# A change to a kernel

A Trainium2 kernel in raw Bass. Each change is traced through the code before it is run; then its result is given, and at the end why.

## The inputs

From the reference program:

~~~python
kernel_name = 'mk_sandwich_d2_jaxref_r8_311a29'
~~~

The reference program's inputs, by name, type and shape:

~~~text
L0_attn_x: float32 [1, 1024, 512]
L0_attn_Wq: float32 [512, 512]
L0_attn_Wkv: float32 [512, 256]
L0_attn_Wo: float32 [512, 512]
L0_attn_bo: float32 [512]
L0_ffn_gate_t: int32 [1792, 512]
L0_ffn_up_t: int32 [1792, 512]
L0_ffn_down_t: int32 [512, 1792]
L0_ffn_gate_s: float32 [1792]
L0_ffn_up_s: float32 [1792]
L0_ffn_down_s: float32 [512]
L1_ffn_gate_w: float32 [1376, 512]
L1_ffn_up_w: float32 [1376, 512]
L1_ffn_down_w: float32 [512, 1376]
L1_ffn_gate_a: float32 [16, 512]
L1_ffn_gate_b: float32 [1376, 16]
L1_ffn_up_a: float32 [16, 512]
L1_ffn_up_b: float32 [1376, 16]
L1_ffn_down_a: float32 [16, 1376]
L1_ffn_down_b: float32 [512, 16]
~~~

## The kernel

This version passes the check below. Parts that the changes do not touch are left out, as marked.

~~~python
from contextlib import ExitStack
import concourse.bass as bass
from concourse import mybir
P = 128
T, D = 1024, 512
NT, ND = T // P, D // P
H, G, HD = 32, 8, 16
REP = H // G
TERMS = ((0, 0), (0, 1), (1, 0), (1, 1), (0, 2), (2, 0))
QROWS = HD * len(TERMS)
MROWS = 3
RING = 3
# ... lines 13 to 16 left out
FF0, FF1, RANK = 1792, 1376, 16
N0, N1 = FF0 // P, -(-FF1 // P)
TAIL = FF1 - (N1 - 1) * P
FF1P = N1 * P
LAGS = D // 2 + 1
TOPK = 6
# ... lines 23 to 28 stand in the diff
def row_tile(pos):
    return NT - 1 - (pos - LEAD) % NT
def unit(pos, h, c):
    before = sum(REP * len(chunks(row_tile(i))) for i in range(pos))
# ... lines 33 to 39 left out
class Chain:
    def __init__(self, engine, sem, base=0):
        self.engine, self.sem, self.n = engine, sem, base
    def later(self, instruction):
        self.n = self.n + 1
        instruction.then_inc(self.sem, 1)
    def settle(self):
        self.engine.wait_ge(self.sem, self.n)
    def __call__(self, instruction):
        self.later(instruction)
        self.settle()
def build(nc, x_in, Wq, Wkv, Wo, bo, gate_t, up_t, down_t, gate_s, up_s, down_s,
          gate_w, up_w, down_w, gate_a, gate_b, up_a, up_b, down_a, down_b, dft, power, inverse, out):
    with ExitStack() as ctx:
        def sb(name, shape, dt=F32):
            return ctx.enter_context(nc.sbuf_tensor(name, shape, dt))
        def sem(name):
            return ctx.enter_context(nc.semaphore(name))
# ... lines 58 to 60 left out
        arena = sb("arena", [P, int(ARENA * 256)])
        def room(kib, shape, dt=F32):
            n = 1
            for k in shape:
                n *= k
            words = -(-n * (4 if dt in (F32, I32) else 2) // 4)
            start = int(kib * 256)
            assert start + words <= ARENA * 256
            v = arena[:, start:start + words]
            v = v if dt == F32 else v.bitcast(dt)
            names = "abcd"[:len(shape)]
            if len(shape) > 1:
                v = v.rearrange("p (" + " ".join(names) + ") -> p " + " ".join(names),
                                **{names[i]: shape[i] for i in range(len(shape))})
            return v
# ... lines 76 to 78 left out
        w0g = room(37, [ND, FF0], F16)
        w0u = room(51, [ND, FF0], F16)
        w0d = room(65, [N0, D], BF16)
# ... lines 82 to 94 left out
        wkv = room(88, [ND, 2 * G * HD])
        wk = room(92, [ND, P])
        xnt = room(96, [ND, T])
# ... lines 98 to 110 stand in the diff
        w1g = room(80, [2, ND, FF1], F16)
        w1u = room(101.5, [2, ND, FF1], F16)
        xt = room(123, [2, 2, ND, CH], F16)
        y = room(139, [SUB, D])
        corr = [room(113.75, [SUB, D + 2]), room(59, [SUB, D + 2])]
        u_sb = room(147, [2, CH])
        wspec = room(152, [ND, CH])
        sqp = room(160, [2, ND, CH], F16)
        wt = room(168, [2, ND, CH], F16)
        nat = room(180.25, [SUB, 2, D], F16)
        hid = room(188.25, [2, 2, CH], F16)
# ... lines 122 to 143 left out
        ps = ctx.enter_context(nc.psum_tensor("ps", [P, 8, 512], F32))
        def s_bank(g, u):
            if isinstance(g, int) and EARLY_UNITS <= UNITS * g + u < AHEAD_UNITS:
                return ps[:, (UNITS * g + u) % 4, :]
            return ps[:, u % 2, :]
        st_bank = lambda n: ps[:, 2 + 2 * (n % 2):4 + 2 * (n % 2), :]
        o_bank = ps[:, 6:8, :]
# ... lines 151 to 170 left out
        def rsqrt(link, n):
            v, r = var[:, 0:n], rstd[:, 0:n]
            link(nc.vector.tensor_scalar(r.bitcast(I32), v.bitcast(I32), -0.5, float(0x5F3759DF), ALU.mult, ALU.add))
            for _ in range(3):
# ... lines 175 to 177 left out
                link(nc.vector.scalar_tensor_tensor(out=r, in0=nw[:, 1, 0:n], scalar=1.5, in1=r,
                                                    op0=ALU.add, op1=ALU.mult))
        XS, WS, TS = 2.0 ** 10, 2.0 ** 8, 2.0 ** 10
        EXPONENT = 0x7F800000
        y_ready, y_free = sem("y_ready"), sem("y_free")
# ... lines 183 to 195 left out
        prep_stored = [sem("prep_stored0"), sem("prep_stored1")]
        exps_ready, pw_stored, pw_loaded = sem("exps_ready"), sem("pw_stored"), sem("pw_loaded")
        prep_chain = sem("prep_chain")
# ... lines 199 to 205 stand in the diff
            sem("f_ready"), sem("f_taken"), sem("sq_ready"), sem("sqh_ready"), sem("sqp_ready"), sem("c_ready"))
        top_ready, e_ready = sem("top_ready"), sem("e_ready")
        wf_ready, wf_taken, prod_ready, prodh_ready, prodp_ready = (
            sem("wf_ready"), sem("wf_taken"), sem("prod_ready"), sem("prodh_ready"), sem("prodp_ready"))
        f1_ready = sem("f1_ready")
        x_done, pick_done = sem("x_done"), sem("pick_done")
        w16_d = [dram("w0g_d", [FF0, D], F16), dram("w0u_d", [FF0, D], F16), dram("w0d_d", [D, FF0], BF16)]
        lora_d = dram("lora_d", [2, FF1, D])
        lorad_d = dram("lorad_d", [D, FF1])
        w1n_d = dram("w1n_d", [4, FF1, D], F16)
        w1dn_d = dram("w1dn_d", [2, D, FF1P], F16)
# ... lines 217 to 219 left out
        sc0 = sb("sc0", [P, 4, N0])
        ex0 = sb("ex0", [P, 4, N0])
# ... lines 222 to 231 left out
        rsum = sb("rsum", [P, 8])
# ... lines 233 to 235 left out
        NA = 2 * D + FF1
# ... lines 237 to 241 left out
        lora_bt = room(63, [NB, P], BF16)
        lora_b = room(69.5, [NB, RANK])
        lora_bres = room(71.25, [NB, RANK])
# ... lines 245 to 251 stand in the diff
                return 4 + i
            n = 2 * N0 + AT1.get(stage, 0) if c else N0 + AT0.get(stage, N0)
            return (2 * (n % 2) + i) % 4
        def height(m, n):
            return TAIL if m < 2 and n == N1 - 1 else P
        def sp_early(sp):
# ... lines 258 to 263 stand in the diff
                sp.dma_start(lora_b[:, m * N1:(m + 1) * N1 - 1, :], b[0:full, :].rearrange("(n p) r -> p n r", p=P)).then_inc(lora_in, 16)
                sp.dma_start(lora_b[0:TAIL, (m + 1) * N1 - 1, :], b[full:FF1, :]).then_inc(lora_in, 16)
            sp.dma_start(lora_b[:, 2 * N1:NB, :], down_b.rearrange("(n p) r -> p n r", p=P)).then_inc(lora_in, 16)
            for at, a in zip(A_AT, (gate_a, up_a, down_a)):
                sp.dma_start(lora_a[0:RANK, at:at + a.shape[1]], a).then_inc(lora_in, 16)
        def sp_lora_stack(sp):
            sp.wait_ge(lora_split, 1)
            sp.dma_start_transpose(lora_bt[:, :, :], lora_bs.rearrange("p n c -> p (n c)")).then_inc(lora_stacked, 16)
            for t, (_, piece) in enumerate(TERMS):
                sp.dma_start(lora_at[RANK * t:RANK * (t + 1), :], lora_ap[0:RANK, piece, :]).then_inc(lora_stacked, 16)
        def lora_tile(w, m, n, j):
            if m < 2:
                return w[m][n * P:n * P + height(m, n), :]
            return w[2][n * P:(n + 1) * P, j * (FF1 // 4):(j + 1) * (FF1 // 4)]
# ... lines 278 to 280 left out
        def transposes(sp, use, dst):
            for i in range(SUB):
                sp.wait_ge(nat_ready, SUB * use + i + 1)
                sp.dma_start_transpose(dst.rearrange("p i c n -> p (i c) n")[:, :, i * P:(i + 1) * P],
                                       nat[:, i, :, :].rearrange("p i d -> p (i d)")).then_inc(tr_done[use], 16)
# ... lines 286 to 290 left out
        def down_load(sp, o):
            if o > 0:
                sp.wait_ge(pd_used, o)
            sp.dma_start(prep_dp, lorad_d[o * P:(o + 1) * P, :]).then_inc(pd_loaded, 16)
# ... lines 295 to 297 left out
        def sp_rest(sp):
# ... lines 299 to 301 left out
            for c in range(2):
                transposes(sp, c, xt[:, c])
            sp.wait_ge(y_free, 4 * 2)
# ... lines 305 to 311 left out
            prep_store(sp, N1 - 2, 1, P)
            prep_store(sp, N1 - 1, 0, TAIL)
# ... lines 314 to 321 stand in the diff
            for o in range(2):
                down_load(sp, o + 1)
                down_store(sp, o)
            transposes(sp, 3, wt)
# ... lines 326 to 333 stand in the diff
                sp.wait_ge(pd_stored[b], 16 * ND // 2)
            sp.wait_ge(prep_stored[0], 16 * (N1 // 2 + 1))
# ... lines 336 to 341 left out
            transposes(sp, 4, xt[:, 1])
            sp.wait_ge(gu_ready, 2 * N0)
            for piece in range(2):
                sp.dma_start_transpose(w1d[:, piece], w1dn_d[piece]).then_inc(w1_loaded[2], 16)
            transposes(sp, 5, xt[:, 0])
            sp.wait_ge(y_free, 4 * 5)
            sp.wait_ge(drow_stored, 16)
            sp.dma_start(row_b[:, :], drow_d.rearrange("(a d) -> a d", a=1).broadcast_to([P, D])).then_inc(drow_loaded, 16)
            transposes(sp, 6, wt)
            transposes(sp, 7, xt[:, 1])
            for c in range(2):
                sp.wait_ge(x_done, c + 1)
                sp.dma_start(out[0].rearrange("(t p) d -> p t d", p=P)[:, SUB * c:SUB * (c + 1), :],
                             x[:, SUB * c:SUB * (c + 1), :]).then_inc(out_done, 16)
# ... lines 356 to 364 stand in the diff
                link.settle()
                for i in range(SUB):
                    link.later(nc.vector.bn_aggr(mv[:, i, :], stats[:, i, :]))
                link.settle()
                link(nc.vector.tensor_scalar(var[:, 0:SUB], mv[:, 0:SUB, 1], LN_EPS, None, ALU.add))
                rsqrt(link, SUB)
            moments()
            for i in range(SUB):
                link.later(nc.vector.tensor_scalar(y[:, i, :], y[:, i, :], mv[:, i, 0:1], rstd[:, i:i + 1],
                                                   ALU.subtract, ALU.mult))
            link.settle()
            if use is None:
                nc.vector.tensor_tensor(xc, xc, y, ALU.add).then_inc(x_done, 1)
                dve.wait_ge(x_done, c + 1)
                return
            link(nc.vector.tensor_tensor(xc, xc, y, ALU.add))
            for i in range(SUB):
                link.later(nc.vector.bn_stats(stats[:, i, :], xc[:, i, :]))
            moments()
            link(nc.vector.tensor_scalar(rstd[:, 0:SUB], rstd[:, 0:SUB], XS, None, ALU.mult))
            for i in range(SUB):
# ... lines 386 to 392 stand in the diff
            for i in range(SUB):
                link.later(nc.vector.tensor_copy(nat[:, i, 0, :], v[:, i, :]))
            link.settle()
            for i in range(SUB):
                nc.vector.tensor_tensor(nat[:, i, 1, :], v[:, i, :], nat[:, i, 0, :], ALU.subtract).then_inc(nat_ready, 1)
            dve.wait_ge(nat_ready, SUB * (use + 1))
        def exponent(link, to, of, least):
            link(nc.vector.tensor_scalar(to.bitcast(I32), of.bitcast(I32), EXPONENT, None, ALU.bitwise_and))
            link(nc.vector.tensor_scalar(to, to, least, None, ALU.max))
        def inverse_of(link, to, of, shift):
            link(nc.vector.tensor_scalar(to.bitcast(I32), of.bitcast(I32), -1.0, float((254 + shift) << 23), ALU.mult, ALU.add))
        def lora_pieces(dve, link):
# ... lines 405 to 409 left out
            link.later(nc.vector.tensor_copy(p[:, :, slots[0][0], :], b))
            link(nc.vector.tensor_copy(ap[0], a))
            link.later(nc.vector.tensor_tensor(r, b, p[:, :, slots[0][0], :], ALU.subtract))
            link(nc.vector.tensor_tensor(ar, a, ap[0], ALU.subtract))
            link.later(nc.vector.tensor_copy(p[:, :, slots[1][0], :], r))
            link(nc.vector.tensor_copy(ap[1], ar))
            link.later(nc.vector.tensor_tensor(p[:, :, slots[2][0], :], r, p[:, :, slots[1][0], :], ALU.subtract))
            for piece in range(2):
                for t in slots[piece][1:]:
                    link.later(nc.vector.tensor_copy(p[:, :, t, :], p[:, :, slots[piece][0], :]))
            link.settle()
            nc.vector.tensor_tensor(ap[2], ar, ap[1], ALU.subtract).then_inc(lora_split, 1)
        def scales0(dve, link):
# ... lines 423 to 434 left out
            for ht in range(N0):
                nc.vector.tensor_scalar(w0d[:, ht, :], w0d[:, ht, :], ex0[:, 0, ht:ht + 1], None, ALU.mult).then_inc(scales0_ready, 1)
        def prepare_hidden(dve, link):
            link(nc.vector.memset(e1[:, :, :], 1.0))
            def tile(ht, b, h, use):
                chain = Chain(dve, prep_chain, PREP_LINKS * ht)
                p, e = prep_p[0:h, b, :, :], e1[0:h, :, bass.ds(ht, 1)]
                dve.wait_ge(prep_loaded[b], 16 * (use + 1))
# ... lines 443 to 445 left out
                if not isinstance(use, int) or use > 0:
                    dve.wait_ge(prep_stored[b], 16 * use)
# ... lines 448 to 450 left out
                for m in range(2):
                    nc.vector.scalar_tensor_tensor(out=prep_n[0:h, b, 2 * m + 1, :], in0=p[:, m, :], scalar=ie1[0:h, m, :],
                                                   in1=prep_n[0:h, b, 2 * m, :], op0=ALU.mult, op1=ALU.subtract).then_inc(prep_done, 1)
# ... lines 454 to 466 left out
        def prepare_down(dve, link, tiles):
            for o in tiles:
                dn = prep_dn[o % 2]
                if o < 2:
                    link(nc.vector.memset(dn[:, :, FF1:FF1P], 0.0))
                dve.wait_ge(pw_loaded, 16)
                dve.wait_ge(pd_loaded, 16 * (o + 1))
                nc.vector.tensor_tensor(prep_de[:, :], prep_dp, prep_pw[:, :], ALU.mult).then_inc(pd_used, 1)
                dve.wait_ge(pd_used, o + 1)
                scaled_pieces(dve, link, prep_de[:, :], f1[:, o:o + 1], ie1[:, 0, :], dn[:, 0, 0:FF1], dn[:, 1, 0:FF1], pd_done,
# ... lines 477 to 480 left out
        def scaled_pieces(dve, link, v, e, ie, high, low, done, stored):
# ... lines 482 to 486 left out
            link(nc.vector.tensor_scalar(high, v, ie, None, ALU.mult))
            nc.vector.scalar_tensor_tensor(out=low, in0=v, scalar=ie, in1=high, op0=ALU.mult, op1=ALU.subtract).then_inc(done, 1)
        def correlations(dve, link, c, i):
            dve.wait_ge(c_ready, SUB * c + i + 1)
            cr, p = corr[c][:, i, :], ps[:, bank("correlate", c, i), :]
            link(nc.vector.tensor_scalar(cr[:, 0:LAGS], p[:, 0:LAGS], 2.0 ** -14, None, ALU.mult))
            nc.vector.tensor_scalar(cr[:, LAGS:D], p[:, D - LAGS:0:-1], 2.0 ** -14, None, ALU.mult).then_inc(y_free, 1)
            dve.wait_ge(y_free, SUB * (3, 6)[c] + i + 1)
        def top_lags(dve, link, c, i):
            n = SUB * c + i
            cr = corr[c][:, i, :]
# ... lines 498 to 507 left out
            dve.wait_ge(pick_done, n + 1)
        def softmax_sums(dve, link, c):
# ... lines 510 to 516 stand in the diff
            half = ND // 2
            for j in range(half):
                a, b = spec[c][:, j, :], spec[c][:, half + j, :]
                al, be = wspec[:, j, :], wspec[:, half + j, :]
                t = y
                link.later(nc.vector.tensor_tensor(t[:, 0, :], a, al, ALU.mult))
                link.later(nc.vector.tensor_tensor(t[:, 1, :], b, be, ALU.mult))
                link.later(nc.vector.tensor_tensor(t[:, 2, :], a, be, ALU.mult))
                link.later(nc.vector.tensor_tensor(t[:, 3, :], b, al, ALU.mult))
                link.settle()
                if j == 0:
                    nc.vector.scalar_tensor_tensor(out=prod[c][2 * j], in0=t[:, 1, :], scalar=notdc[:, 0:1], in1=t[:, 0, :],
                                                   op0=ALU.mult, op1=ALU.add).then_inc(prod_ready, 1)
                    link(nc.vector.tensor_tensor(prod[c][2 * j + 1], t[:, 2, :], t[:, 3, :], ALU.subtract))
                    nc.vector.tensor_copy(prod[c][1][0:1, :], t[0:1, 1, :]).then_inc(prod_ready, 1)
                else:
                    nc.vector.tensor_tensor(prod[c][2 * j], t[:, 0, :], t[:, 1, :], ALU.add).then_inc(prod_ready, 1)
                    nc.vector.tensor_tensor(prod[c][2 * j + 1], t[:, 2, :], t[:, 3, :], ALU.subtract).then_inc(prod_ready, 1)
                dve.wait_ge(prod_ready, 4 * c + 2 * j + 2)
        prod = [[sq[c][:, 0, :], sq[c][:, 1, :], spec[c][:, 0, :], spec[c][:, ND // 2, :]] for c in range(2)]
        def dve_rest(dve):
# ... lines 538 to 540 left out
            def add_bias(i):
                return nc.vector.tensor_tensor(y[:, i, :], ps[:, 4 + i, :], row_b[:, :], ALU.add)
            def by_row_scale(i):
                return nc.vector.tensor_tensor(y[:, i, :], ps[:, 4 + i, :], row_b[:, :], ALU.mult)
            for c in range(2):
                norm_add(dve, link, c, c, c, add_bias, c)
            prepare_hidden(dve, link)
            dve.wait_ge(rows_loaded, 32)
            norm_add(dve, link, 2, 2, 0, by_row_scale, 2)
# ... lines 550 to 552 left out
            def weights(c, use):
                link(nc.vector.memset(corr[c][:, :, D:D + 2], SENT))
                for i in range(SUB):
# ... lines 556 to 567 stand in the diff
            norm_add(dve, link, 3, 4, 1, by_row_scale, 4)
            rolled(0, 5, 5)
            weights(1, 6)
# ... lines 571 to 573 left out
            for c in range(2):
                norm_add(dve, link, 6 + c, 8 + c, c, by_row_scale, None)
# ... lines 576 to 586 left out
        def lora_take(act, k):
            m, n, _ = lora_jobs[k]
            h, w = (height(m, n), D) if m < 2 else (P, FF1 // 4)
# ... lines 590 to 592 left out
            nc.scalar.copy(lora_out[0:h, k % 4, 0:w], ps[0:h, lora_bank(k), 0:w]).then_inc(lora_taken, 1)
# ... lines 594 to 600 left out
        def spectrum(act, c, ft):
            k = 4 * c + ft
            act.wait_ge(f_ready, k + 1)
            nc.scalar.activation(spec[c][:, ft, :], ps[:, bank("rows", c, ft), :], ACT.Copy, scale=1.0 / (XS * TS)).then_inc(f_taken, 1)
            if k >= 2:
                act.wait_ge(sqp_ready, k - 1)
            nc.scalar.activation(sq[c][:, k % 2, :], ps[:, bank("rows", c, ft), :], ACT.Square, scale=1.0 / (4 * XS * TS)).then_inc(sq_ready, 1)
            if c:
                act.wait_ge(y_ready, 5 * SUB)
            act.wait_ge(sq_ready, k + 1)
            nc.scalar.copy(sqp[:, 0, ft, :], sq[c][:, k % 2, :]).then_inc(sqh_ready, 1)
        def lag_terms(act, c, i):
# ... lines 613 to 619 left out
            nc.scalar.activation(expc[:, i % 2, :], corr[c][:, i, 0:D], ACT.Exp, bias=ntop[:, 0:1]).then_inc(e_ready, 1)
        act_chain = sem("act_chain")
        def act_rest(act):
            act.wait_ge(scales0_ready, 1)
            act_ffn(act, 0, N0, lambda ht: sc0[:, 2, ht], lambda ht: sc0[:, 3, ht], P, 0, 2)
            def rows_spectrum(c):
                for ft in range(ND):
                    spectrum(act, c, ft)
            def first_spectrum():
                act.wait_ge(prep_stored[0], 16 * (N1 // 2 + 1))
# ... lines 630 to 642 stand in the diff
                act.wait_ge(wf_ready, 4 * c + ft + 1)
# ... lines 644 to 649 stand in the diff
                act.wait_ge(prod_ready, 4 * c + k + 1)
                ft = (k // 2) + 2 * (k % 2)
                nc.scalar.copy(sqp[:, 0, ft, :], prod[c][k]).then_inc(prodh_ready, 1)
# ... lines 653 to 666 left out
        def act_ffn(act, base, tiles, gate_scale, up_scale, tail, before, q, inserts={}):
            def tile(ht, h, first):
# ... lines 669 to 674 left out
                nc.scalar.activation(sg[0:h, b, :], ps[0:h, 2 * b, :], ACT.Silu, scale=gsc[0:h, :]).then_inc(sg_ready, 1)
                nc.scalar.activation(u_sb[0:h, b, :], ps[0:h, 2 * b + 1, :], ACT.Copy, scale=usc[0:h, :]).then_inc(gu_free, 1)
            def high(ht, h, first):
# ... lines 678 to 681 left out
                elif before:
                    act.wait_ge(y_ready, SUB * q)
                nc.scalar.copy(hid[0:h, 0, n % 2, :], hs[0:h, n % 2, :]).then_inc(hi_ready, 1)
            def steps(ht):
                tile(ht, P, False)
                high(ht - 1, P, False)
# ... lines 688 to 691 left out
            high(0, P, True)
# ... lines 693 to 698 left out
        def pool_lora(pool):
            for k, (m, n, j) in enumerate(lora_jobs):
# ... lines 701 to 703 left out
                nc.gpsimd.tensor_tensor(lora_out[0:h, k % 4, 0:w], lora_out[0:h, k % 4, 0:w], lora_w[0:h, k % 4, 0:w],
                                        ALU.add).then_inc(lora_added, 1)
# ... lines 706 to 712 left out
        def power_low(pool, c):
            for ft in range(ND):
                pool.wait_ge(sqh_ready, 4 * c + ft + 1)
                nc.gpsimd.tensor_tensor(sqp[:, 1, ft, :], sq[c][:, ft % 2, :], sqp[:, 0, ft, :], ALU.subtract).then_inc(sqp_ready, 1)
        def product_low(pool, c):
            for k in range(4):
                pool.wait_ge(prodh_ready, 4 * c + k + 1)
                ft = (k // 2) + 2 * (k % 2)
                nc.gpsimd.tensor_tensor(sqp[:, 1, ft, :], prod[c][k], sqp[:, 0, ft, :], ALU.subtract).then_inc(prodp_ready, 1)
        def pool_ffn(pool, base, tiles, tail, inserts={}):
            def product(ht, h, first):
                n = base + ht
                pool.wait_ge(gu_free, n + 1)
                pool.wait_ge(sg_ready, n + 1)
                if not first or base > 0:
                    pool.wait_ge(hid_ready, n - 1)
                    pool.wait_ge(hi_ready, n - 1)
                nc.gpsimd.tensor_tensor(hs[0:h, n % 2, :], sg[0:h, n % 2, :], u_sb[0:h, n % 2, :], ALU.mult).then_inc(hs_ready, 1)
            def low(ht, h, first):
                n = base + ht
                pool.wait_ge(hi_ready, n + 1)
                nc.gpsimd.tensor_tensor(hid[0:h, 1, n % 2, :], hs[0:h, n % 2, :], hid[0:h, 0, n % 2, :], ALU.subtract).then_inc(hid_ready, 1)
# ... lines 735 to 737 left out
            product(2, P, False)
            low(1, P, True)
            def steps(ht):
                product(ht, P, False)
                low(ht - 1, P, False)
            all_tiles(pool, tiles, steps, inserts, 3)
            product(tiles - 1, tail, False)
            low(tiles - 2, P, False)
            low(tiles - 1, tail, False)
        TWO = ((0, 0), (0, 1))
        THREE = ((0, 0), (0, 1), (1, 0))
        def lora_job(pe, k, m, n, j):
# ... lines 750 to 754 left out
            h, w = (height(m, n), D) if m < 2 else (P, FF1 // 4)
            nc.tensor.matmul(ps[0:h, lora_bank(k), 0:w], lora_bt[0:QROWS, m * N1 + n, 0:h],
                             lora_at[0:QROWS, A_AT[m] + j * w:A_AT[m] + (j + 1) * w], start=True, stop=True).then_inc(lora_ready, 1)
        def pe_rest(pe):
# ... lines 759 to 761 left out
            def out_rows(c, i, chunks_of_ctx):
                for kt in chunks_of_ctx:
                    last = nc.tensor.matmul(ps[:, 4 + i, :], ctxt[:, kt, (SUB * c + i) * P:(SUB * c + i + 1) * P], wo[:, kt, :],
                                            start=kt == 0, stop=kt == ND - 1)
                return last
# ... lines 767 to 771 left out
            for i in range(SUB):
                out_rows(0, i, [ND - 1]).then_inc(y_ready, 1)
            for i in range(SUB):
                pe.wait_ge(y_free, i + 1)
                out_rows(1, i, range(ND)).then_inc(y_ready, 1)
            for i in range(3):
                pe.wait_ge(w0_loaded[i], 16)
            pe.wait_ge(scales0_ready, N0)
# ... lines 780 to 791 stand in the diff
                    free(i)
                    product(pe, ps[:, bank("correlate", c, i), 0:LAGS], lambda w, kt: sqp[:, w, kt, i * P:(i + 1) * P],
                            lambda r, kt: pow_sb[:, r, kt, :], c_ready)
            def weight_spectra(c, free):
# ... lines 796 to 809 stand in the diff
                    def free(i, ht=ht):
                        if i % 2 == 0:
                            banks_free(base + ht - 1 + i // 2)
                    def before(stage=stage, free=free, taken=taken, n=n):
                        stage(c, free)
                        pe.wait_ge(taken, n - 2)
                    run.setdefault(ht, []).append(before)
                    run.setdefault(ht + 1, []).insert(0, lambda taken=taken, n=n: pe.wait_ge(taken, n))
                return {ht: lambda fs=fs: [f() for f in fs] for ht, fs in run.items()}
# ... lines 819 to 848 stand in the diff
                if not first or base > 0:
                    pe.wait_ge(gu_free, n - 1)
                    pe.wait_ge(sg_ready, n - 1)
                for o, w in ((0, gate), (1, up)):
                    for kt in range(ND):
                        for t in terms:
                            last = nc.tensor.matmul(ps[0:h, 2 * (n % 2) + o, :], w(t[0])[:, kt, bass.ds(ht * P, h)],
                                                    xt[:, c, t[1], kt, :], start=(kt, t) == (0, terms[0]),
                                                    stop=(kt, t) == (ND - 1, terms[-1]))
                last.then_inc(gu_ready, 1)
            def out_of(ht, h, first, last_tile):
                n = base + ht
                pe.wait_ge(hid_ready, n + 1)
                for i in range(SUB):
                    if first:
                        pe.wait_ge(y_free, SUB * (k - 1) + i + 1)
                    for t in down_terms:
                        last = nc.tensor.matmul(ps[:, 4 + i, :], hid[0:h, t[0], n % 2, i * P:(i + 1) * P], down(t[1])[0:h, ht, :],
                                                start=first and t == down_terms[0], stop=last_tile and t == down_terms[-1])
                    if last_tile:
                        last.then_inc(y_ready, 1)
                if not last_tile:
                    last.then_inc(down_done, 1)
# ... lines 872 to 923 left out
        def ctx_store(sp, g, upper, stored=None):
# ... lines 925 to 928 left out
        def sp_group(sp, g, shape, upper=0, w0=None):
# ... lines 930 to 964 left out
        def row_max(dve, g, pos, first):
            qt = row_tile(pos)
            for h in range(REP):
                for c, (k0, k1, diagonal) in enumerate(chunks(qt)):
# ... lines 969 to 971 left out
                    if diagonal:
                        to = mx[:, h, qt:qt + 1] if c == 0 else mx2[:, h, qt - NT // 2:qt - NT // 2 + 1]
# ... lines 974 to 978 left out
                        nc.vector.tensor_tensor_reduce(
                            out=junk[:, h, 0:w], in0=s_bank(g, u)[:, 0:w], in1=strip[:, D - w:D], scale=1.0, scalar=3.0 * NEG,
                            op0=ALU.add, op1=ALU.max, accum_out=to).then_inc(s_taken, 1)
# ... lines 982 to 984 left out
        def max_pieces(dve, g):
            dve.wait_ge(s_taken, UNITS * (g + 1))
            n = Chain(dve, max_chain, 4 * g)
            half = NT // 2
# ... lines 989 to 996 left out
            nc.vector.tensor_tensor(p3[:, 2], mr[:, :, :], p3[:, 1], ALU.subtract).then_inc(m3_ready, 1)
# ... lines 998 to 1009 left out
        def dve_group(dve, g, shape):
            for kt in range(NT):
                to = ahead(g, kt, shape)
# ... lines 1013 to 1023 left out
        def act_group(act, g, shape):
            for kt in range(NT):
                for h in range(REP):
# ... lines 1027 to 1030 left out
                    nc.scalar.activation(probs[:, kt % 2, h, kt * P:T],
                                         st_bank(h).rearrange("p b n -> p (b n)")[:, kt * P:T],
                                         ACT.Exp, scale=HD ** -0.5).then_inc(p_ready, 1)
# ... lines 1034 to 1050 left out
        def scores_t(pe, g, kt, h, b, shape):
# ... lines 1052 to 1055 left out
            last = nc.tensor.matmul(st_bank(h)[:, b, q0 - b * 512:512], kt6[0:QROWS + MROWS, g, kt * P:(kt + 1) * P],
                                    qt6[0:QROWS + MROWS, g % RING, h, q0:q1], start=True, stop=True)
            if b == 1:
                last.then_inc(st_ready, 1)
        def row_ranges(kt):
            return [(max(q, kt * P), q + 2 * P) for q in range(T - 2 * P, kt * P - 2 * P, -2 * P)]
        def weighted(pe, g, kt, i, shape):
# ... lines 1063 to 1072 left out
            for h in range(REP):
                last = nc.tensor.matmul(o_bank[32 * h:32 * h + 32, b, q0 - b * 512:q1 - b * 512], vcur[:, kt, :],
                                        probs[:, kt % 2, h, q0:q1], start=kt == 0 and q1 % 512 == 0, stop=(kt + 1) * P == (b + 1) * 512,
                                        tile_position=(0, 32 * h))
            if last_range:
                last.then_inc(pv_done, 1)
        def pe_group(pe, g, shape):
            pe.wait_ge(m_loaded, 16 * (g + 1))
            for kt in range(NT):
                to = ahead(g, kt, shape)
                halves = 2 if kt < NT // 2 else 1
                for slot in range(REP * halves):
                    h, half = divmod(slot, halves)
                    if to:
                        scores(pe, *to, h, half, False)
                    scores_t(pe, g, kt, h, half if halves == 2 else 1, shape)
# ... lines 1089 to 1096 left out
        def _(sp):
            for half in range(2):
                sp.dma_start(x[:, 4 * half:4 * half + 4, :], x_in[0].rearrange("(t p) d -> p t d", p=P)[:, 4 * half:4 * half + 4, :]).then_inc(x_loaded[half], 16)
            sp.dma_start(wkv, Wkv.rearrange("(c p) n -> p c n", p=P)).then_inc(wkv_loaded, 16)
            sp.dma_start(wq, Wq.rearrange("(c p) n -> p c n", p=P)).then_inc(wq_loaded, 16)
            for upper in range(2):
                half = slice(upper * D // 2, (upper + 1) * D // 2)
                sp.dma_start(wo[upper * P // 2:(upper + 1) * P // 2, :, :],
                             Wo[half, :].rearrange("(c p) n -> p c n", p=P // 2)).then_inc(wo_loaded, 16)
# ... lines 1106 to 1108 left out
            for j in range(1 + ND):
# ... lines 1110 to 1113 left out
                if j == 0:
                    sp.wait_ge(pieces_stored[0], 48)
                    for s, (_, kp) in enumerate(TERMS):
# ... lines 1117 to 1123 left out
            sp.wait_ge(pieces_stored[1], 48 * 2)
            sp_early(sp)
            load_q(sp, 1)
# ... lines 1127 to 1132 stand in the diff
            sp_group(sp, G - 2, G - 2, 1, 2)
            sp_group(sp, G - 1, G - 1, 1)
            for hop in range(4):
# ... lines 1136 to 1163 left out
        def _(dve):
            link = Chain(dve, dve_chain)
            link.later(nc.vector.memset(m3[:, :], 0.0))
# ... lines 1167 to 1170 left out
            for t in range(NT):
                if t == 4:
                    dve.wait_ge(x_loaded[1], 16)
                link.later(nc.vector.bn_stats(stats[:, t, :], x[:, t, :]))
# ... lines 1175 to 1180 left out
            for t in range(NT):
                nc.vector.tensor_scalar(xn[:, t, :], x[:, t, :], mv[:, t, 0:1], rstd[:, t:t + 1],
                                        ALU.subtract, ALU.mult).then_inc(xn_ready, 1)
            lora_pieces(dve, link)
            for j in range(1 + ND):
# ... lines 1186 to 1190 left out
                nc.vector.tensor_tensor(res[:, b, :], ps[:, 2 + 2 * b:4 + 2 * b, :].rearrange("p b n -> p (b n)"), pc[0][:, b, :],
                                        ALU.subtract).then_inc(res_ready, 1)
                dve.wait_ge(res_ready, j + 1)
                link(nc.vector.tensor_copy(pc[1][:, b, :], res[:, b, :]))
                nc.vector.tensor_tensor(pc[2][:, b, :], res[:, b, :], pc[1][:, b, :], ALU.subtract).then_inc(pieces_ready, 1)
# ... lines 1196 to 1204 left out
        def _(act):
# ... lines 1206 to 1208 left out
            for t in range(NT):
                act.wait_ge(xnt_psum, t + 1)
                nc.scalar.copy(xnt[:, :, t * P:(t + 1) * P],
                               ps[:, t, :].rearrange("p (c q) -> p c q", c=ND)).then_inc(xnt_ready, 1)
            for j in range(1 + ND):
# ... lines 1214 to 1220 left out
                nc.scalar.copy(pc[0][:, b, :], ps[:, 2 + 2 * b:4 + 2 * b, :].rearrange("p b n -> p (b n)")).then_inc(piece0, 1)
                if j == 0:
                    act.wait_ge(v_psum, 1)
                    nc.scalar.copy(vall[:, :, :, :].rearrange("p t g d -> p (t g d)"),
                                   ps[:, 6:8, :].rearrange("p b n -> p (b n)")).then_inc(v_ready, 1)
# ... lines 1226 to 1236 left out
        def _(pe):
            pe.wait_ge(ident_ready, 1)
            for t in range(NT):
                pe.wait_ge(xn_ready, t + 1)
                for c in range(ND):
                    last = nc.tensor.transpose(ps[:, t, c * P:(c + 1) * P], xn[:, t, c * P:(c + 1) * P], ident[:, :])
                last.then_inc(xnt_psum, 1)
# ... lines 1244 to 1246 left out
            def project(j, weights, between):
                for half in range(2):
                    for c in range(ND):
                        last = nc.tensor.matmul(ps[:, 2 + 2 * (j % 2) + half, :], weights(c), xnt[:, c, half * 512:(half + 1) * 512],
                                                start=c == 0, stop=c == ND - 1)
                        if (half, c) == (1, ND - 1):
                            last.then_inc(proj_psum, 1)
# ... lines 1254 to 1261 left out
            for t in range(NT):
                for c in range(ND):
                    last = nc.tensor.matmul(ps[:, 6 + t // 4, (t % 4) * P:(t % 4 + 1) * P], xnt[:, c, t * P:(t + 1) * P],
                                            kvw[:, c, :, 1, :], start=c == 0, stop=c == ND - 1)
            last.then_inc(v_psum, 1)
# ... lines 1267 to 1295 left out
def tables():
    import numpy as np
    n, half = np.arange(D), D // 2
    def angle(a, b):
        return 2 * np.pi * (np.outer(a, b) % D) / D
# ... lines 1301 to 1313 stand in the diff
        "L1_ffn_gate_w", "L1_ffn_up_w", "L1_ffn_down_w", "L1_ffn_gate_a", "L1_ffn_gate_b",
        "L1_ffn_up_a", "L1_ffn_up_b", "L1_ffn_down_a", "L1_ffn_down_b"]
_OUTS = [((1, T, D), "float32")]
def kernel(**inputs):
# ... lines 1318 to 1328 left out
    for name, a in zip(("dft", "power", "inverse"), tables()):
        give(f"table_{name}_dram", a)
    for i, (shape, dtype) in enumerate(_OUTS):
# ... lines 1332 to 1335 left out
~~~

## The check

Each version is built for the chip and then run in the instruction-level simulator with its race detector on. The run must end, and the outputs must be finite and agree with the reference within bounds. A version can fail by a data race, a semaphore race, a deadlock, NaN or inf, wrong values, a read of memory that it has not written, or a refusal by the build. The simulator fills memory that was never written with NaN and refuses most reads of bytes that still belong to an earlier tile. The race detector takes semaphore waits and drains, with what follows from them, as order. Queue order serves between TensorE's matmuls and transposes, except in the row-tile case below; on another engine it does not order a compute instruction's write after an earlier compute instruction's read, whatever the distance. It also counts as data races, when nothing orders them, two engines on one PSUM bank and 32-partition quadrant, reads included; two matmuls from different row tiles of one tiling mode into one bank and quadrant; and two Pool instructions in which different Q7 cores both read or both write the same 16 partitions, the cores being counted from each operand's start partition. A wait on an engine's compute instruction covers its earlier compute instructions. Most reads of SBUF or PSUM bytes last written under another tensor's name are refused, padding included.

## Change 1, to the kernel above

~~~diff
--- before.py
+++ after.py
@@ -23,6 +23,8 @@
 SENT = -3.0e38
 PICKED = 3.0e38
 CH, SUB = T // 2, 4
+FORWARD = ((0, 0), (0, 1), (1, 2), (2, 0), (2, 1), (3, 3))
+BACK = (((0, 0), (2, D // 2), 0, D // 2), ((1, D), D // 2, P), ((3, D + P), D // 2 + P, P))
 F32, F16, BF16, I32 = mybir.dt.float32, mybir.dt.float16, mybir.dt.bfloat16, mybir.dt.int32
 ALU = mybir.AluOpType
 ACT = mybir.ActivationFunctionType
@@ -98,13 +100,14 @@
         xn = room(152, [NT, D])
         prep_p = room(96, [2, 2, D])
         prep_n = room(104, [2, 4, D], F16)
-        prep_dp = room(29, [FF1])
+        prep_dp = room(31.5, [FF1])
         prep_dn = [room(80, [2, FF1P], F16), room(85.5, [2, FF1P], F16)]
         prep_de = room(91, [FF1])
         prep_pw = room(96.375, [FF1])
-        dft_sb = room(16, [2, ND, D], F16)
-        pow_sb = room(24, [2, ND, LAGS], F16)
-        inv_sb = room(28.5, [2, ND, D], F16)
+        dft_sb = room(16, [2, len(FORWARD), P], F16)
+        inv_sb = room(19, [2, D + D // 2], F16)
+        pow_sb = room(22, [2, ND, LAGS], F16)
+        odd = room(26.25, [SUB, D // 2])
         w1d = room(37, [2, N1, D], F16)
         spec = [room(101.75, [ND, CH]), room(67.25, [ND, CH])]
         sq = [room(109.75, [2, CH]), room(75.25, [2, CH])]
@@ -199,7 +202,8 @@
         pd_loaded, pd_used, pd_done, pd_stored = sem("pd_loaded"), sem("pd_used"), sem("pd_done"), [sem("pd_stored0"), sem("pd_stored1")]
         drow_stored, drow_loaded = sem("drow_stored"), sem("drow_loaded")
         w1_loaded = [sem(f"w1_loaded{i}") for i in range(3)]
-        tables_loaded, inverse_loaded = sem("tables_loaded"), sem("inverse_loaded")
+        tables_loaded = sem("tables_loaded")
+        sums_ready, back_taken = sem("sums_ready"), sem("back_taken")
         gu_ready, gu_free, sg_ready, hs_ready, hi_ready, hid_ready, down_done = (
             sem("gu_ready"), sem("gu_free"), sem("sg_ready"), sem("hs_ready"), sem("hi_ready"), sem("hid_ready"), sem("down_done"))
         f_ready, f_taken, sq_ready, sqh_ready, sqp_ready, c_ready = (
@@ -245,7 +249,7 @@
         lora_out = room(176, [4, D])
         lora_w = room(152, [4, D])
         lora_jobs = [(m, n, 0) for m in range(2) for n in range(N1)] + [(2, n, j) for n in range(ND) for j in range(4)]
-        AT0 = {"rows": 5, "correlate": 7, "lags": 8, "spectrum": 13}
+        AT0 = {"rows": 8, "correlate": 10, "lags": 10}
         AT1 = {"spectrum": 4, "pieces": 5, "back": 6}
         def bank(stage, c, i):
             if c and stage == "correlate":
@@ -258,6 +262,10 @@
             sp.dma_start(sc0[:, 0, :], gate_s.rearrange("(n p) -> p n", p=P), allow_slow_non_contiguous=True).then_inc(scales0_loaded, 16)
             sp.dma_start(sc0[:, 1, :], up_s.rearrange("(n p) -> p n", p=P), allow_slow_non_contiguous=True).then_inc(scales0_loaded, 16)
             sp.dma_start(row_b[:, :], bo.rearrange("(a d) -> a d", a=1).broadcast_to([P, D])).then_inc(rows_loaded, 16)
+        def sp_tables(sp):
+            sp.dma_start(dft_sb, dft.rearrange("i (c p) n -> p i c n", p=P)).then_inc(tables_loaded, 16)
+            sp.dma_start(pow_sb, power.rearrange("i (c p) n -> p i c n", p=P)).then_inc(tables_loaded, 16)
+            sp.dma_start(inv_sb, inverse.rearrange("i p n -> p i n")).then_inc(tables_loaded, 16)
         def sp_lora(sp):
             full = (N1 - 1) * P
             for m, b in enumerate((gate_b, up_b)):
@@ -314,8 +322,6 @@
             sp.wait_ge(exps_ready, 1)
             sp.dma_start(pw_d.rearrange("(n p) -> p n", p=P), pw1[:, :], allow_slow_non_contiguous=True).then_inc(pw_stored, 16)
             down_load(sp, 0)
-            sp.dma_start(dft_sb, dft.rearrange("i (c p) n -> p i c n", p=P)).then_inc(tables_loaded, 16)
-            sp.dma_start(pow_sb, power.rearrange("i (c p) n -> p i c n", p=P)).then_inc(tables_loaded, 16)
             sp.wait_ge(pw_stored, 16)
             sp.dma_start(prep_pw[:, :], pw_d[0:FF1].rearrange("(a n) -> a n", a=1).broadcast_to([P, FF1])).then_inc(pw_loaded, 16)
             transposes(sp, 2, xt[:, 0])
@@ -326,8 +332,6 @@
             down_load(sp, 3)
             for o in range(2, ND):
                 down_store(sp, o)
-            sp.wait_ge(pd_used, ND)
-            sp.dma_start(inv_sb, inverse.rearrange("i (c p) n -> p i c n", p=P)).then_inc(inverse_loaded, 16)
             sp.wait_ge(f1_ready, 1)
             sp.dma_start(drow_d.rearrange("(n p) -> p n", p=P), f1[:, :], allow_slow_non_contiguous=True).then_inc(drow_stored, 16)
             for b in range(2):
@@ -356,9 +360,10 @@
             sp.wait_ge(out_done, 32)
         def norm_add(dve, link, q, k, c, take, use):
             for i in range(SUB):
-                dve.wait_ge(y_ready, SUB * q + i + 1)
-                take(i).then_inc(y_free, 1)
-                dve.wait_ge(y_free, SUB * k + i + 1)
+                if take:
+                    dve.wait_ge(y_ready, SUB * q + i + 1)
+                    take(i).then_inc(y_free, 1)
+                    dve.wait_ge(y_free, SUB * k + i + 1)
                 link.later(nc.vector.bn_stats(stats[:, i, :], y[:, i, :]))
             xc = x[:, SUB * c:SUB * (c + 1), :]
             def moments():
@@ -386,7 +391,29 @@
                 link.later(nc.vector.tensor_scalar(y[:, i, :], xc[:, i, :], mv[:, i, 0:1], rstd[:, i:i + 1],
                                                    ALU.subtract, ALU.mult))
             link.settle()
+            if q in (2, 3):
+                fold(link)
             pieces(dve, link, use, y)
+        H2 = D // 2
+        def fold(link):
+            low, high = y[:, :, 0:H2], y[:, :, H2:D]
+            link.later(nc.vector.tensor_tensor(odd, low, high, ALU.subtract))
+            link(nc.vector.tensor_tensor(low, low, high, ALU.add))
+            rising, falling = odd[:, :, 1:P], odd[:, :, H2 - 1:P:-1]
+            link.later(nc.vector.tensor_tensor(y[:, :, H2 + 1:H2 + P], rising, falling, ALU.subtract))
+            link.later(nc.vector.tensor_tensor(y[:, :, H2 + P:D - 1], rising, falling, ALU.add))
+            link(nc.vector.tensor_copy(y[:, :, H2:D:H2 - 1], odd[:, :, 0:H2:P]))
+        def unfold(dve, link, c, k):
+            z = wspec
+            dve.wait_ge(back_taken, SUB * (c + 1))
+            even, cosine, sine = z[:, :, 0:H2], z[:, :, H2 + 1:H2 + P], z[:, :, H2 + P:D - 1]
+            link.later(nc.vector.tensor_tensor(odd[:, :, 1:P], cosine, sine, ALU.add))
+            link.later(nc.vector.tensor_tensor(odd[:, :, H2 - 1:P:-1], sine, cosine, ALU.subtract))
+            link(nc.vector.tensor_copy(odd[:, :, 0:H2:P], z[:, :, H2:D:H2 - 1]))
+            link.later(nc.vector.tensor_tensor(y[:, :, 0:H2], even, odd, ALU.add))
+            nc.vector.tensor_tensor(y[:, :, H2:D], even, odd, ALU.subtract).then_inc(y_free, SUB)
+            link.settle()
+            dve.wait_ge(y_free, SUB * (k + 1))
         def pieces(dve, link, use, v):
             if use > 0:
                 dve.wait_ge(tr_done[use - 1], 16 * SUB)
@@ -510,7 +537,7 @@
             r = rsum[:, SUB * c:SUB * (c + 1)]
             dve.wait_ge(e_ready, SUB * (c + 1))
             link(nc.vector.reciprocal(r, wsum[:, SUB * c:SUB * (c + 1)]))
-            link(nc.vector.tensor_scalar(r, r, 2.0 ** -22, None, ALU.mult))
+            nc.vector.tensor_scalar(r, r, 2.0 ** -22, None, ALU.mult).then_inc(sums_ready, 1)
         def spectra(dve, link, c):
             dve.wait_ge(wf_taken, 4 * (c + 1))
             dve.wait_ge(sqp_ready, 4 * (c + 1))
@@ -556,12 +583,12 @@
                     correlations(dve, link, c, i)
                 for i in range(SUB):
                     top_lags(dve, link, c, i)
+                fold(link)
                 pieces(dve, link, use, y)
                 softmax_sums(dve, link, c)
             def rolled(c, k, use):
-                norm_add(dve, link, 4 + c, k, c,
-                         lambda i: nc.vector.tensor_scalar(y[:, i, :], ps[:, bank("back", c, i), :], rsum[:, SUB * c + i:SUB * c + i + 1],
-                                                           None, ALU.mult), use)
+                unfold(dve, link, c, k)
+                norm_add(dve, link, 4 + c, k, c, None, use)
             weights(0, 3)
             prepare_down(dve, link, (2, 3))
             spectra(dve, link, 0)
@@ -630,13 +657,15 @@
                 act.wait_ge(prep_stored[1], 16 * (N1 // 2))
                 rows_spectrum(0)
             act_ffn(act, N0, N0, lambda ht: sc0[:, 2, ht], lambda ht: sc0[:, 3, ht], P, 1, 3,
-                    {AT0["rows"]: first_spectrum, AT0["spectrum"]: lambda: weight_spectrum(act, 0),
+                    {AT0["rows"]: first_spectrum,
                      **{AT0["lags"] + i: lambda i=i: lag_terms(act, 0, i) for i in range(SUB)}})
+            weight_spectrum(act, 0)
             product_high(act, 0)
+            back_take(act, 0)
             rows_spectrum(1)
             act_ffn(act, 2 * N0, N1, lambda ht: gs1[:, ht], lambda ht: r1[:, ht], TAIL, 2, 5,
                     {0: lambda: [lag_terms(act, 1, i) for i in range(SUB)], AT1["spectrum"]: lambda: weight_spectrum(act, 1),
-                     AT1["pieces"]: lambda: product_high(act, 1)})
+                     AT1["pieces"]: lambda: product_high(act, 1), AT1["back"]: lambda: back_take(act, 1)})
             act_ffn(act, 2 * N0 + N1, N1, lambda ht: gs1[:, ht], lambda ht: r1[:, ht], TAIL, 3, 7)
         def weight_spectrum(act, c):
             for ft in range(ND):
@@ -644,6 +673,13 @@
                 if c:
                     act.wait_ge(prod_ready, 4)
                 nc.scalar.activation(wspec[:, ft, :], ps[:, bank("spectrum", c, ft), :], ACT.Copy, scale=16.0 / TS).then_inc(wf_taken, 1)
+        def back_take(act, c):
+            act.wait_ge(sums_ready, c + 1)
+            for i in range(SUB):
+                k = SUB * c + i
+                act.wait_ge(y_ready, SUB * (4 + c) + i + 1)
+                nc.scalar.activation(wspec[:, i, :], ps[:, bank("back", c, i), :], ACT.Copy,
+                                     scale=rsum[:, k:k + 1]).then_inc(back_taken, 1)
         def product_high(act, c):
             act.wait_ge(c_ready, SUB * (c + 1))
             for k in range(4):
@@ -780,12 +816,14 @@
             def banks_free(n):
                 pe.wait_ge(gu_free, n)
                 pe.wait_ge(sg_ready, n)
+            def folded(ft):
+                return [(n, kt) for n, (f, kt) in enumerate(FORWARD) if f == ft]
             def rows_spectrum(c, free):
                 pe.wait_ge(tr_done[(2, 4)[c]], 16 * SUB)
                 for ft in range(ND):
                     free(ft)
-                    product(pe, ps[:, bank("rows", c, ft), :], lambda w, kt: dft_sb[:, w, kt, ft * P:(ft + 1) * P],
-                            lambda r, kt: xt[:, c, r, kt, :], f_ready)
+                    product(pe, ps[:, bank("rows", c, ft), :], lambda w, k: dft_sb[:, w, k[0], :],
+                            lambda r, k: xt[:, c, r, k[1], :], f_ready, folded(ft))
             def correlate(c, free):
                 pe.wait_ge(sqp_ready, 4 * (c + 1))
                 for i in range(SUB):
@@ -796,14 +834,15 @@
                 pe.wait_ge(tr_done[(3, 6)[c]], 16 * SUB)
                 for ft in range(ND):
                     free(ft)
-                    product(pe, ps[:, bank("spectrum", c, ft), :], lambda w, kt: dft_sb[:, w, kt, ft * P:(ft + 1) * P],
-                            lambda r, kt: wt[:, r, kt, :], wf_ready)
+                    product(pe, ps[:, bank("spectrum", c, ft), :], lambda w, k: dft_sb[:, w, k[0], :],
+                            lambda r, k: wt[:, r, k[1], :], wf_ready, folded(ft))
             def back(c, free):
                 pe.wait_ge(prodp_ready, 4 * (c + 1))
                 for i in range(SUB):
                     free(i)
-                    product(pe, ps[:, bank("back", c, i), :], lambda w, kt: sqp[:, w, kt, i * P:(i + 1) * P],
-                            lambda r, kt: inv_sb[:, r, kt, :], y_ready)
+                    for *parts, to, width in BACK:
+                        product(pe, ps[:, bank("back", c, i), to:to + width], lambda w, k: sqp[:, w, k[0], i * P:(i + 1) * P],
+                                lambda r, k: inv_sb[:, r, k[1]:k[1] + width], y_ready if to + width == D else None, parts)
             def stages(base, c, at):
                 run = {}
                 for ht, stage, taken, n in at:
@@ -819,30 +858,29 @@
             pe.wait_ge(tr_done[0], 16 * SUB)
             pe_ffn(pe, 0, N0, P, 0, 2, lambda p: w0g, lambda p: w0u, lambda p: w0d, TWO, ((0, 0), (1, 0)))
             pe.wait_ge(tr_done[1], 16 * SUB)
-            pe.wait_ge(tables_loaded, 32)
+            pe.wait_ge(tables_loaded, 48)
             pe_ffn(pe, N0, N0, P, 1, 3, lambda p: w0g, lambda p: w0u, lambda p: w0d, TWO, ((0, 0), (1, 0)),
-                   stages(N0, 0, ((AT0["rows"], rows_spectrum, sq_ready, 4), (AT0["correlate"], correlate, y_free, 4 * SUB),
-                                  (AT0["spectrum"], weight_spectra, wf_taken, 4))))
+                   stages(N0, 0, ((AT0["rows"], rows_spectrum, sq_ready, 4), (AT0["correlate"], correlate, y_free, 4 * SUB))))
             banks_free(2 * N0)
-            pe.wait_ge(inverse_loaded, 16)
-            pe.wait_ge(wf_taken, 4)
-            back(0, lambda i: None)
-            rows_spectrum(1, lambda ft: pe.wait_ge(y_free, 5 * SUB + ft + 1))
+            weight_spectra(0, lambda ft: None)
+            back(0, lambda i: pe.wait_ge(wf_taken, 4))
+            rows_spectrum(1, lambda ft: pe.wait_ge(back_taken, ft + 1))
             correlate(1, lambda i: pe.wait_ge(y_free, 4 * SUB + i + 1))
             for m in range(3):
                 pe.wait_ge(w1_loaded[m], 32)
             pe.wait_ge(tr_done[5], 16 * SUB)
             w1 = lambda p: w1g[:, p], lambda p: w1u[:, p], lambda p: w1d[:, p]
             pe_ffn(pe, 2 * N0, N1, TAIL, 0, 7, *w1, THREE, ((0, 0), (1, 0), (0, 1)),
-                   stages(2 * N0, 1, ((AT1["spectrum"], weight_spectra, wf_taken, 8), (AT1["back"], back, y_free, 8 * SUB))))
+                   stages(2 * N0, 1, ((AT1["spectrum"], weight_spectra, wf_taken, 8), (AT1["back"], back, back_taken, 2 * SUB))))
             pe.wait_ge(tr_done[7], 16 * SUB)
             pe_ffn(pe, 2 * N0 + N1, N1, TAIL, 1, 9, *w1, THREE, ((0, 0), (1, 0), (0, 1)))
-        def product(pe, to, lhs, rhs, ready):
-            for kt in range(ND):
+        def product(pe, to, lhs, rhs, ready, parts=range(ND)):
+            for kt in parts:
                 for w, r in THREE:
-                    last = nc.tensor.matmul(to, lhs(w, kt), rhs(r, kt), start=(kt, w, r) == (0, 0, 0),
-                                            stop=(kt, w, r) == (ND - 1, 1, 0))
-            last.then_inc(ready, 1)
+                    last = nc.tensor.matmul(to, lhs(w, kt), rhs(r, kt), start=(kt, w, r) == (parts[0], 0, 0),
+                                            stop=(kt, w, r) == (parts[-1], 1, 0))
+            if ready:
+                last.then_inc(ready, 1)
         def pe_ffn(pe, base, tiles, tail, c, k, gate, up, down, terms, down_terms, inserts={}):
             def hidden(ht, h, first):
                 n = base + ht
@@ -1127,6 +1165,7 @@
             for hop in range(3):
                 maxima_hop(sp, 0, hop)
             sp_group(sp, 0, 0, 0, 0)
+            sp_tables(sp)
             with sp.Fori(1, ND + 1) as g:
                 sp_group(sp, g, 1)
             sp_group(sp, ND + 1, 1, 1, 1)
@@ -1301,13 +1340,19 @@
     def in_pieces(a):
         high = a.astype(np.float16)
         return np.stack([high, (a - high).astype(np.float16)])
-    f = np.arange(half)
-    forward = np.concatenate([np.cos(angle(n, f)), np.sin(angle(n, f))], 1)
-    forward[:, half] = np.cos(angle(n, [half]))[:, 0]
-    twice = np.where(f == 0, 1.0, 2.0)[:, None] / D
-    power = np.concatenate([twice * np.cos(angle(f, n)), 2.0 / D * np.cos(angle(f, n))], 0)
-    back = np.concatenate([twice * np.cos(angle(f, n)), -2.0 / D * np.sin(angle(f, n))], 0)
-    power[half] = back[half] = np.cos(angle([half], n))[0] / D
+    even, odd = 2 * np.arange(P), 2 * np.arange(P) + 1
+    low, rising, falling = n[:half], n[:P], n[1:P + 1]
+    cosines, sines = np.cos(angle(low, even)), np.sin(angle(low, even))
+    sines[:, 0] = np.cos(angle(low, [half]))[:, 0]
+    forward = np.concatenate([cosines, np.cos(angle(rising, odd)), sines, np.sin(angle(falling, odd))], 0)
+    twice = np.where(even == 0, 1.0, 2.0)[:, None] / D
+    nyquist = np.cos(angle([half], n))[0] / D
+    power = [twice * np.cos(angle(even, n)), 2.0 / D * np.cos(angle(odd, n))]
+    power = np.concatenate(power + [2.0 / D * np.cos(angle(even, n)), power[1]], 0)
+    back = np.concatenate([twice * np.cos(angle(even, low)), -2.0 / D * np.sin(angle(even, low)),
+                           2.0 / D * np.cos(angle(odd, rising)), -2.0 / D * np.sin(angle(odd, falling))], 1)
+    power[half] = nyquist
+    back[0, half:D] = nyquist[:half]
     return in_pieces(forward * 2.0 ** 10), in_pieces(power[:, :LAGS] * 2.0 ** 18), in_pieces(back * 2.0 ** 18)
 _INS = ["L0_attn_x", "L0_attn_Wq", "L0_attn_Wkv", "L0_attn_Wo", "L0_attn_bo",
         "L0_ffn_gate_t", "L0_ffn_up_t", "L0_ffn_down_t", "L0_ffn_gate_s", "L0_ffn_up_s", "L0_ffn_down_s",
~~~

### Trace

1. The hunks in order.
- `FORWARD` (6 table/chunk pairs) and `BACK` (3 column groups) are added.
- Rooms move: `prep_dp` 31.5, `dft_sb` 16, `inv_sb` 19, `pow_sb` 22, new `odd` 26.25.
- `inverse_loaded` goes; `sums_ready` and `back_taken` are new.
- `AT0`: rows 8, correlate 10, lags 10, no "spectrum" key.
- `sp_tables`: three DMAs on `tables_loaded`.
- Two hunks remove the old table loads from `sp_rest`, with `wait_ge(pd_used, ND)`.
- `norm_add`: `take` becomes optional.
- `fold` is called for q = 2, 3; `fold` and `unfold` are defined on `y`, `odd`, `wspec`, `y_free`.
- `softmax_sums` increments `sums_ready`.
- `weights` calls `fold`; `rolled` calls `unfold`.
- ACT order: `weight_spectrum(0)`, `product_high(0)`, `back_take(0)`; `back_take(1)` at ht 6.
- `back_take` copies PSUM into `wspec`.
- Three PE hunks in all; two hold `folded` and new operands of `rows_spectrum`, `weight_spectra` and `back`.
- PE order and waits change; `product` takes `parts`.
- `sp_tables` is issued after `sp_group` 0.
- `tables()` is rebuilt.

2. Space, in bytes per partition. `dft_sb` 2·6·128·2 = 3072, KiB 16 to 19. `inv_sb` 2·768·2 = 3072, 19 to 22. `pow_sb` 2·4·257·2 = 4112, ending at byte 26640, below `odd` at 26880. `odd` 4·256·4 = 4096, ending at 30976. `prep_dp` starts at 32256 and takes 5504, ending at 37760, below `w0g` at 37888. The five rooms are disjoint. With `inv_sb` clear of `prep_dp`, the removed `pd_used` wait has nothing left to guard.

3. Early table load. Does anything occupy KiB 16 to 26 during attention? The rooms of lines 76 to 78 and 82 to 94 are left out, so this is not decided. PE waits `tables_loaded` 48, the full count of three DMAs, before any table read.

4. Table shapes. `forward` has 256+128+256+128 = 768 rows = 6·128, matching `dft_sb`. `back` is [128, 768], matching `inv_sb`. `power` has 4·128 rows. `folded(0)` = [(0,0),(1,1)], `folded(1)` = [(2,2)], `folded(2)` = [(3,0),(4,1)], `folded(3)` = [(5,3)]. Every index is in range.

5. PSUM groups in `back`. Columns are 0:256, 256:384 and 384:512 of one bank, each opened with `start` on `parts[0]`. The Trainium skill, "PSUM — Partial Sum Buffer", states that a first matmul clears the written-bits of the bank but not the data. Each group ends before the next opens, so the finished columns survive. Only the last group has `to + width == D`, which gives one `y_ready` per i, as before.

6. Banks. `bank("spectrum", 0, i)` now falls back to n = 28, banks 0 to 3. `banks_free(2 * N0)` precedes it. `back(0)` uses the same banks after `wf_taken` 4. `rows_spectrum(1)` has n = 28 and waits `back_taken` ft+1, which ACT raises after reading bank ft. For c = 1, `back` has n = 34; PE waits `back_taken` 6, then 8 at ht 7. Rows 0 sits at n = 22 (banks 2·0+i) and correlate 0 at n = 24, each released by its `taken` wait. Each handover has its wait.

7. `y_free` by hand. Three `norm_add` calls give 12, correlations 0 give 16, `norm_add(3, 4)` 20, `unfold(0)` jumps to 24, correlations 1 give 28, `unfold(1)` jumps to 32, and the last two calls give 40. Printed waits: 1 to 20, 24, 25 to 28, 32, 33 onward. None falls inside 21 to 23 or 29 to 31. The increment of 4 is new. The Trainium skill, "Trainium Kernel Development and Optimization", gives 1 as the step for compute semaphores; whether the builder refuses 4 is not shown by the printed lines.

8. Deadlock with lags and correlate both at ht 10? ACT's `lag_terms(0, 0)` needs `top_lags`, which follows four correlations. PE's `correlate` needs `gu_free` and `sg_ready` 23, then 24, that is tile ht 9, which ACT finishes in `steps(9)`. It also needs `sqp_ready` 4 from the rows stage at ht 8. Lags run at ht 10 to 13, and 13 was an insert point before. After the FFN the chain is `tr_done[3]`, `wf_ready`, `wf_taken` 4, `spectra`, `prodh_ready`, `prodp_ready` 4, `back`, `y_ready` 17 to 20, `back_take`, `unfold`. `sums_ready` 1 is raised in `weights(0)`, earlier on DVE. The printed waits form a line, not a cycle; `all_tiles` and the Pool inserts are left out.

9. `wspec` reuse. Does `back_take(c)` overwrite what `spectra` reads? It waits `y_ready`, which follows `prodp_ready`, `prodh_ready` and `prod_ready` 4(c+1), raised after `link.settle()` on those reads. Does `weight_spectrum(1)` overwrite what `unfold(0)` reads? It waits `wf_ready` 5, which follows `tr_done[6]` and `nat_ready` from `pieces` use 6, later on DVE than `unfold(0)`. Both are ordered. `rsum` as a scale operand is covered by `act.wait_ge(sums_ready, c + 1)`.

10. `unfold`. It writes `odd` columns 1 to 127, 255 down to 129 (127 elements each), and 0 and 128: all 256 columns, disjoint, settled by the `link(...)` copy. The two writes of `y` are to disjoint halves and only read `even` and `odd`. Earlier readers of `y` are closed by the `nat_ready` or `prod_ready` wait. `link.settle()` and `wait_ge(y_free, ...)` precede `bn_stats`.

11. `fold`, first call, `norm_add` with q = 2. `link.settle()` orders the normalised `y` before it. Then:
`link.later(nc.vector.tensor_tensor(odd, low, high, ALU.subtract))` reads `y[:, :, 0:256]`.
`link(nc.vector.tensor_tensor(low, low, high, ALU.add))` writes `y[:, :, 0:256]`.
Is there a wait between them? `later` only attaches the increment. `__call__` receives an instruction already emitted and places its `settle` after it. So the two are adjacent on the DVE queue, and the first wait comes after both. The check does not take queue order on this engine as ordering a write after an earlier read. The write of `low` is unordered against the read of `low`, over all 128 partitions and 4·256 columns. The pair recurs at q = 3 and in both `weights` calls.

12. The rest of `fold`. After that settle, three instructions read `odd` and write `y` columns 257 to 383, 384 to 510, and 256 and 511. These are disjoint, the reads of `high` are already settled, and the closing `link` precedes `pieces`. All operands are fp32 SBUF starting at partition 0.

13. Weighing. The read-then-write pair of step 11 is present on every schedule and is reached at the third `norm_add`, before any `unfold`, `back` or output value. Steps 3 and 7 could come earlier, but they rest on unseen lines or on builder behaviour; a clash in step 3 would most likely be a data race as well. Numerical error in the folded tables would show only at the end. The forecast is a data race on `y[:, :, 0:256]` between the first two instructions of `fold`.

Verdict before the run: it fails with a data race (chance of passing: 7 in 100).

### Result

The version passed the check. It also gave the right result on a Trainium2 chip.

## Why change 1 passed

A near version failed with a data race:

~~~text
RaceCondition: Single-core race (core 0)
WRITE(arena) without proper synchronization with prior op WRITE(arena) which is Activation instruction #506, but this WRITE is only synchronized with Activation instructions through #505. The current op is SDMA packets on HWDGE queue of SP (qSPDynamicHW) engines 0,1,2,3,4,5,6,7,8,9,10,11,12,13,14,15 (#264 on engine 0).
Prior Instruction I-4540 : ACT Activation wait:S[y_ready]>=17 out=[dt.float32@arena_set+29120:[[51840, 128], [1, 512]]] in=[dt.float32@ps_set:[[4096, 128], [1, 512]], 0, dt.float32@rsum_set:[[8, 128], [1, 1]], 0] func=ActivationFunctionType.Copy  update:S[back_taken]++1
[cut]
~~~

From that version to this one:

~~~diff
--- before.py
+++ after.py
@@ -405,5 +405,5 @@
             link(nc.vector.tensor_copy(y[:, :, H2:D:H2 - 1], odd[:, :, 0:H2:P]))
         def unfold(dve, link, c, k):
-            z = corr[c]
+            z = wspec
             dve.wait_ge(back_taken, SUB * (c + 1))
             even, cosine, sine = z[:, :, 0:H2], z[:, :, H2 + 1:H2 + P], z[:, :, H2 + P:D - 1]
@@ -679,5 +679,5 @@
                 k = SUB * c + i
                 act.wait_ge(y_ready, SUB * (4 + c) + i + 1)
-                nc.scalar.activation(corr[c][:, i, 0:D], ps[:, bank("back", c, i), :], ACT.Copy,
+                nc.scalar.activation(wspec[:, i, :], ps[:, bank("back", c, i), :], ACT.Copy,
                                      scale=rsum[:, k:k + 1]).then_inc(back_taken, 1)
         def product_high(act, c):
~~~

The riskiest new access is `back_take`, where ACT copies PSUM into the arena. The near version wrote `corr[c][:, i, 0:D]`. `corr[0]` is `room(113.75, ...)`, word 113.75·256 = 29120, the `arena_set+29120` of I-4540. Its wait `y_ready>=17` is `SUB * (4 + c) + i + 1` at c = 0, i = 0.

That room lies inside `w1u`, which runs from KiB 101.5 for 22016 bytes to KiB 123. The other writer is an SP DMA, likely a load of `w1u` (its line is left out). The message gives the rule: the DMA was ordered only through Activation #505, and the copy is #506.

This version writes `wspec[:, i, :]`, and `unfold` reads `z = wspec`. That room is KiB 152 to 160, clear of `w1g`, `w1u` and `w1d`. Its neighbours in time are ordered by the code. `back_take` waits on `y_ready`, which follows `prodp_ready`, `prodh_ready` and `prod_ready`, raised after the settled reads in `spectra`. `unfold` waits on `back_taken`. The second `weight_spectrum` waits on `wf_ready` 5, which follows `tr_done[6]` and a `pieces` call later on DVE than the first `unfold`.

The unwaited read and write of `low` in `fold` stand in this version. The detector did not report them, and the chip result was right.

The trace in hindsight. Step 11 led to a wrong forecast, a data race on `low`. Its reading of `Chain` is right: no wait stands between the two instructions. It assumed that the check's rule on a write after an earlier read must flag this pair. The pass shows only that the detector did not report it, and no message explains why.

The visible feature left unweighed is that `tensor_tensor(low, low, high, ALU.add)` works in place and itself reads `low`; no message or run shown says whether this matters to the detector. The Trainium skill, "VectorE: DVE Perf Modes", measures stale data between two unwaited VectorE instructions only for a read after a write. Step 13 made this one pair near certain.

Step 9 ordered `wspec` correctly but never compared its room with the DMA destinations, where the near version broke. The counts of steps 2, 6, 7 and 12 recount correctly.

To carry over. When a change gives a PSUM copy a destination in a shared arena, compute its byte range and compare it with every room that a DMA fills in the same phase. An adjacent VectorE pair whose second instruction updates in place what the first one read passed here, so such a pair alone does not make a race certain.
